# A change to a kernel

A Trainium2 kernel in raw Bass. Each change is traced through the code before it is run; then its result is given, and at the end why.

## The inputs

From the reference program:

~~~python
kernel_name = 'mk_decoder_preln_d4_seqx_r8_21dc7b'
~~~

The reference program's inputs, by name, type and shape:

~~~text
x: float32 [2, 512, 128]
ctx_768: float32 [2, 77, 96]
mask_BxS2_bf1: bool [2, 77]
mask_BxS2_bk0: bool [2, 77]
L0_attn_c_attn_kernel: float32 [384, 128]
L0_attn_c_attn_bias: float32 [384]
L0_attn_c_proj_kernel: float32 [128, 128]
L0_attn_c_proj_bias: float32 [128]
L0_xattn_g_norm: float32 [128]
L0_xattn_null_kv: float32 [2, 64]
L0_xattn_Wq: float32 [128, 1024]
L0_xattn_Wkv: float32 [96, 2048]
L0_xattn_Wout: float32 [1024, 128]
L0_xattn_g_out: float32 [128]
L0_ffn_Wr: float32 [128, 8]
L0_ffn_br: float32 [8]
L0_ffn_W1: float32 [8, 128, 512]
L0_ffn_b1: float32 [8, 512]
L0_ffn_W2: float32 [8, 512, 128]
L0_ffn_b2: float32 [8, 128]
L1_attn_Wq: float32 [128, 16, 64]
L1_attn_Wkv_down: float32 [128, 32]
L1_attn_Wk_up: float32 [32, 16, 64]
L1_attn_Wv_up: float32 [32, 16, 64]
L1_attn_Wout: float32 [16, 64, 128]
L1_xattn_ln_x_g: float32 [96]
L1_xattn_ln_x_b: float32 [96]
L1_xattn_ln_l_g: float32 [128]
L1_xattn_ln_l_b: float32 [128]
L1_xattn_qn_g: float32 [64]
L1_xattn_kn_g: float32 [64]
L1_xattn_Wq: float32 [128, 128]
L1_xattn_Wkv: float32 [256, 96]
L1_xattn_Wlkv: float32 [256, 128]
L1_xattn_Wo: float32 [128, 128]
L1_xattn_bo: float32 [128]
L1_ffn_w_gate: int32 [384, 128]
L1_ffn_w_up: int32 [384, 128]
L1_ffn_w_down: int32 [128, 384]
L2_attn_w_qkv: float32 [384, 128]
L2_attn_w_proj: float32 [128, 128]
L2_attn_b_proj: float32 [128]
L2_xattn_Wq: float32 [128, 128]
L2_xattn_bq: float32 [128]
L2_xattn_Wk: float32 [96, 128]
L2_xattn_bk: float32 [128]
L2_xattn_Wv: float32 [96, 128]
L2_xattn_bv: float32 [128]
L2_xattn_Wo: float32 [128, 128]
L2_xattn_bo: float32 [128]
L2_ffn_norm_weight: float32 [128]
L2_ffn_router_weight: float32 [16, 128]
L2_ffn_router_bias: float32 [16]
L2_ffn_fc1_weight: float32 [16, 512, 128]
L2_ffn_fc1_bias: float32 [16, 512]
L2_ffn_fc2_weight: float32 [16, 128, 512]
L2_ffn_fc2_bias: float32 [16, 128]
L3_attn_conv_w: float32 [128, 4]
L3_attn_Wq: float32 [128, 64]
L3_attn_Wkg: float32 [128, 64]
L3_attn_Wv: float32 [128, 128]
L3_attn_Wg: float32 [128, 128]
L3_attn_bg: float32 [128]
L3_attn_Wout: float32 [128, 128]
L3_attn_aug_balance: float32 [64]
L3_xattn_w_q: float32 [128, 128]
L3_xattn_b_q: float32 [128]
L3_xattn_w_k: float32 [96, 128]
L3_xattn_b_k: float32 [128]
L3_xattn_w_v: float32 [96, 128]
L3_xattn_b_v: float32 [128]
L3_xattn_w_o: float32 [128, 128]
L3_xattn_b_o: float32 [128]
L3_ffn_Wq: float32 [16, 128, 64]
L3_ffn_Wk: float32 [16, 128, 64]
L3_ffn_Wv: float32 [16, 8, 128, 64]
L3_ffn_Wo: float32 [16, 8, 64, 128]
L3_ffn_Wsel_v: float32 [16, 8, 128]
L3_ffn_Wsel_o: float32 [16, 8, 128]
L3_ffn_ln1_g: float32 [128]
L3_ffn_ln1_b: float32 [128]
L3_ffn_ln2_g: float32 [128]
L3_ffn_ln2_b: float32 [128]
L3_ffn_W1: float32 [128, 512]
L3_ffn_b1: float32 [512]
L3_ffn_W2: float32 [512, 128]
L3_ffn_b2: float32 [128]
~~~

## The kernel

This version passes the check below. Parts that the changes do not touch are left out, as marked.

~~~python
from contextlib import ExitStack
import numpy as np
import concourse.bass as bass
import concourse.mybir as mybir
from concourse.alu_op_type import AluOpType as ALU
ACT = mybir.ActivationFunctionType
AX = mybir.AxisListType
F32 = mybir.dt.float32
BF16 = mybir.dt.bfloat16
I32 = mybir.dt.int32
U8 = mybir.dt.uint8
U32 = mybir.dt.uint32
P = 128
B, S = 2, 512
T = B * S
NT = T // P
NQ = S // P
SC, DC = 77, 96
H = 16
BIG = 3.0e38
LAG = 3
# ... lines 22 to 36 left out
        self.before_scores, self.after = before_scores or {}, after or {}
# ... lines 38 to 47 left out
        self.eng, self.sem, self.n = eng, sem, 0
    def done(self, instruction):
        instruction.then_inc(self.sem, 1)
        self.n = self.n + 1
        self.eng.wait_ge(self.sem, self.n)
def item(m, name, bank, times=1):
# ... lines 54 to 56 left out
    bank, base = m.items[name]
# ... lines 58 to 61 left out
def read(m, eng, name, k=0):
    bank, base = m.items[name]
    eng.wait_ge(m.filled[bank], base + k + 1)
    return m.ps[bank]
def emptied(m, name):
    return m.emptied[m.items[name][0]]
def copied(m, eng, name, k=0):
    bank, base = m.items[name]
    eng.wait_ge(m.emptied[bank], base + k + 1)
# ... lines 71 to 74 left out
        last = nc.vector.bn_stats(m.stats[:, t, :], tile(t))
    m.dve.done(last)
    for t in tiles:
        last = nc.vector.bn_aggr(m.moments[:, t, :], m.stats[:, t, :])
# ... lines 79 to 100 left out
        last = nc.vector.scalar_tensor_tensor(m.xn[:, t, :], tile(t), m.moments[:, t, 0:1], gain, ALU.subtract, ALU.mult)
# ... lines 102 to 105 left out
        last = nc.vector.scalar_tensor_tensor(dst(t), m.xn[:, t, :], m.rstd[:, t:t + 1], added(t), ALU.mult, ALU.add)
# ... lines 107 to 113 left out
IDLE_BANK = 3
def keep_busy(nc, m, n, bank=IDLE_BANK):
    for _ in range(n):
        nc.tensor.matmul(m.ps[bank][:, 0:P], m.ident[:, :], m.ident[:, :], start=True, stop=True, skip_group_check=True)
def busy_through_norm(nc, pe, m, norm, first, second, third=4):
# ... lines 119 to 127 left out
        bank = fill(m, pe, f"{name}{j}")
# ... lines 129 to 131 left out
def turn_scalar(nc, act, m, name, scale=1.0, bias=0.0):
    for j in range(2):
        bank = read(m, act, f"{name}{j}")
        nc.scalar.activation(m.xn_t[:, j * S:(j + 1) * S], bank[:, :], ACT.Identity, bias=bias,
                             scale=scale).then_inc(emptied(m, f"{name}{j}"), 1)
# ... lines 137 to 142 left out
def attend_tensor(nc, pe, m, a, before=None):
    for k in range(a.steps if a else LAG + NQ):
# ... lines 145 to 166 left out
        g, part = divmod(k - LAG, group_steps)
# ... lines 168 to 175 left out
def attend_vector(nc, dve, m, a, before=None):
    for k in range(a.steps if a else VECTOR_TAKES):
# ... lines 178 to 184 left out
        if c:
            dve.wait_ge(m.exp_done, c.n0 + j + 1)
            nc.vector.reciprocal(m.rsum[:, j % 4:j % 4 + 1], m.sum[:, j % 4:j % 4 + 1]).then_inc(m.rsum_ready, 1)
# ... lines 188 to 193 left out
def attend_scalar(nc, act, m, a, before=None):
# ... lines 195 to 242 left out
        for bank in range(len(T_BANKS)):
# ... lines 244 to 248 left out
def turn_bank(pe, m, use):
    bank, uses, _ = use
    wait(pe, m.quad_taken[bank], uses)
    return m.ps[T_BANKS[bank]]
def turn_filled(eng, m, use):
    bank, _, count = use
# ... lines 255 to 266 left out
def quad_tensor(nc, pe, m, a, q, k, values, q_ready, v_ready, project):
    quad_scores(nc, pe, m, a, 0, (0, 1), q, k, q_ready)
    for i in range(SETS + 2):
# ... lines 270 to 284 left out
        if 0 <= n < SETS:
            b, j, qt = quad_set(n)
            group, first = n // a.group_sets, n % a.group_sets == 0
# ... lines 288 to 311 left out
    bank = turn_filled(eng, m, a.turn[n, kt])
# ... lines 313 to 339 left out
def quad_gpsimd(nc, pool, m, a, groups, shares, output):
    first = m.inverted0[a.name]
    for group in range(groups):
        one = shares(group)
        pool.wait_ge(m.quad_inverted, first + group + 1)
# ... lines 345 to 348 left out
        bank, uses, _ = a.share[group]
        pool.wait_ge(m.quad_taken[bank], uses + 1)
        copied(m, pool, f"{a.name}o{group}")
        to = output(group)
        nc.gpsimd.tensor_tensor(to, to, m.quad_times[:, group % 2, :], ALU.mult).then_inc(m.quad_scaled, 1)
def quad_vector(nc, dve, m, a, invert, before=None):
# ... lines 355 to 363 left out
        if before and i in before:
# ... lines 365 to 417 left out
        bank = fill(m, pe, f"{name}{j}")
# ... lines 419 to 430 left out
        bank = read(m, dve, f"{name}{j}")
        last = nc.vector.tensor_tensor(x[:, 4 * j:4 * j + 4, :], x[:, 4 * j:4 * j + 4, :],
                                       bank[:, :].rearrange("p (t d) -> p t d", d=P), ALU.add)
# ... lines 434 to 437 left out
def l0_attn_scalar(nc, act, m):
# ... lines 439 to 446 left out
    def take_output(b):
        bank = read(m, act, f"l0ao{b}")
        nc.scalar.activation(m.o_t[:, b * S:(b + 1) * S], bank[:, :], ACT.Copy).then_inc(emptied(m, f"l0ao{b}"), 1)
# ... lines 450 to 453 left out
    norm_to_turn(nc, dve, m, begun=False)
# ... lines 455 to 461 left out
        bank = read(m, dve, f"l0v{j}")
# ... lines 463 to 480 left out
XP_BUFFERS = 4
# ... lines 482 to 507 left out
def cross_vector(nc, dve, m, a):
    nk = a.nk
    view = lambda ap: ap.rearrange("p (g h k) -> p g h k", g=2, k=nk)
    spread = lambda ap: ap.rearrange("p (g h o) -> p g h o", g=2, o=1).broadcast_to([P, 2, 4, nk])
    lag = 2 if a.clip else 1
    for k in range(XSTEPS + lag):
        if k < XSTEPS:
# ... lines 515 to 517 left out
            to = view(m.xp[:, k % XP_BUFFERS, 0:8 * nk])
            largest = m.xmax[:, k % 2, :].rearrange("p (g h) -> p g h", g=2)
            if a.clip:
                m.dve.done(nc.vector.tensor_scalar(to, scores, a.clip, -a.clip, ALU.min, ALU.max))
                wait(dve, m.negmax_ready, a.s0 + k - 1)
                nc.vector.tensor_reduce(largest, to, AX.X, ALU.max).then_inc(m.xmax_ready, 1)
            else:
                m.dve.done(nc.vector.tensor_reduce(largest, scores, AX.X, ALU.max))
                nc.vector.tensor_tensor(to, scores, spread(m.xmax[:, k % 2, :]), ALU.subtract).then_inc(m.negmax_ready, 1)
        j = k - lag
        if j >= 0:
# ... lines 529 to 533 left out
            nc.vector.reciprocal(m.xrsum[:, j % 2, :], sums).then_inc(m.rsum_ready, 1)
def cross_scalar(nc, act, m, a, units=cross_units()):
    nk = a.nk
    for k in range(XSTEPS + 2):
        if k < XSTEPS:
            act.wait_ge(m.negmax_ready, a.s0 + k + 1)
            pr = m.xp[:, k % XP_BUFFERS, 0:8 * nk]
            nc.scalar.activation(pr, pr, ACT.Exp).then_inc(m.exp_done, 1)
        j = k - 2
        if j >= 0:
# ... lines 544 to 547 left out
            nc.scalar.activation(m.xpt[0:nk, half, :, qt * P:(qt + 1) * P],
                                 m.psum[0:nk, 4:6, :].rearrange("p g (h q) -> p (g h) q", q=P),
                                 ACT.Copy).then_inc(m.cross_taken, 1)
# ... lines 551 to 567 left out
        bank = fill(m, pe, f"{name}{j}")
# ... lines 569 to 575 left out
        bank = fill(m, pe, f"{turn}{j}")
# ... lines 577 to 580 left out
def copy_out_scalar(nc, act, m, name, dst, scale=1.0, bias=0.0):
    for j in range(2):
        bank = read(m, act, f"{name}{j}")
# ... lines 584 to 594 left out
        bank = fill(m, pe, f"l0xk{g}")
# ... lines 596 to 599 left out
        bank = fill(m, pe, f"l0xv{n}")
# ... lines 601 to 607 left out
        bank = fill(m, pe, f"l0xq{n}")
# ... lines 609 to 628 left out
        bank = fill(m, pe, name)
# ... lines 630 to 641 left out
def l0_cross_scalar(nc, act, m):
# ... lines 643 to 646 left out
    for g in range(NPAIR):
        bank = read(m, act, f"l0xk{g}")
        nc.scalar.activation(m.keys_own[:, :, g * nk:g * nk + SC], bank[:, 0:B * SC].rearrange("p (b k) -> p b k", k=SC),
                             ACT.Copy).then_inc(emptied(m, f"l0xk{g}"), 1)
    for n in range(2 * B):
        b, j = divmod(n, 2)
        bank = read(m, act, f"l0xv{n}")
        nc.scalar.activation(m.context_v[0:SC, b, j * S:(j + 1) * S], bank[0:SC, :], ACT.Copy).then_inc(emptied(m, f"l0xv{n}"), 1)
    turn_scalar(nc, act, m, "l0xn", scale=w["g_norm"])
    for g in range(NPAIR):
        bank = read(m, act, f"l0xq{2 * g}")
        nc.scalar.activation(m.wide[:, g, 0:S], bank[:, :], ACT.Copy,
                             scale=64 ** -0.5).then_inc(emptied(m, f"l0xq{2 * g}"), 1)
    a.unit_done = lambda eng, b, half, qt: read(m, eng, f"l0xo{(b * 2 + half) * 4 + 3}") if qt == 0 else None
    def take_values(n):
        b, half, i = cross_units()[n]
        bank = read(m, act, f"l0xo{n}")
        nc.scalar.activation(m.wide[:, 4 * half + i, b * S:(b + 1) * S], bank[:, :], ACT.Copy).then_inc(emptied(m, f"l0xo{n}"), 1)
    first = NQ + 3
# ... lines 666 to 685 left out
        bank = read(m, dve, f"l0xq{2 * g + 1}")
# ... lines 687 to 743 left out
    bank = fill(m, pe, "l0fr")
    for t in range(NT):
        last = nc.tensor.matmul(bank[:, t * E0:(t + 1) * E0], m.xn_t[:, t * P:(t + 1) * P], w["wr"], start=True, stop=True)
# ... lines 747 to 789 left out
def l0_ffn_scalar(nc, act, m):
# ... lines 791 to 794 left out
    nc.scalar.activation(m.gates[:, :, :], m.gates[:, :, :], ACT.Exp).then_inc(m.router_exp, 1)
    h0 = m.h0["l0f"]
    def one_pass(i):
        for k in range(16):
            s, fc = k // 8, k // 2 % 4
            if isinstance(i, int) and k == GATES_BEHIND:
                for j in range(2):
                    bank = read(m, act, f"l0fg{j}")
                    nc.scalar.activation(m.gate_t[0:E0, j * S:(j + 1) * S], bank[0:E0, :],
                                         ACT.Copy).then_inc(emptied(m, f"l0fg{j}"), 1)
# ... lines 805 to 818 left out
    bank = read(m, dve, "l0fr")
# ... lines 820 to 862 left out
def l1_attn_tensor(nc, pe, m):
    w, a = m.w["l1a"], m.quad["l1a"]
    pe.wait_ge(m.loaded["l1a"], 16)
    bank = fill(m, pe, "l1aa0")
    for h in range(H):
        last = nc.tensor.matmul(bank[:, h * LATENT:(h + 1) * LATENT], w["wq"][0:64, h * P:(h + 1) * P],
                                w["wk_up"][0:64, h * LATENT:(h + 1) * LATENT], start=True, stop=True)
    last.then_inc(filled(m, "l1aa0"), 1)
    bank = fill(m, pe, "l1aw0")
    for h in range(H):
        r, g = divmod(h, GROUP)
        last = nc.tensor.matmul(bank[32 * g:32 * g + 32, r * P:(r + 1) * P], w["wv_up"][0:64, h * LATENT:(h + 1) * LATENT],
                                w["wo"][0:64, h * P:(h + 1) * P], start=True, stop=True, skip_group_check=True)
# ... lines 876 to 880 left out
        bank = fill(m, pe, f"l1al{j}")
        nc.tensor.matmul(bank[:, :], w["down"], m.xn_t[:, j * S:(j + 1) * S], start=True,
                         stop=True).then_inc(filled(m, f"l1al{j}"), 1)
    bank = fill(m, pe, "l1at0")
    for t in range(NT):
        last = nc.tensor.matmul(bank[:, t * LATENT:(t + 1) * LATENT], m.xn_t[:, t * P:(t + 1) * P], w["down"][:, 0:LATENT],
                                start=True, stop=True)
# ... lines 888 to 895 left out
    def q_ready(pe, b, j, qt):
        group = GROUP * b + j
        if qt == 0 and group:
            bank, uses, _ = a.ahead[group]
# ... lines 900 to 910 left out
def l1_attn_scalar(nc, act, m):
    a = m.quad["l1a"]
    bank = read(m, act, "l1aa0")
    nc.scalar.activation(m.lat_q, bank, ACT.Copy, scale=64 ** -0.5).then_inc(emptied(m, "l1aa0"), 1)
    bank = read(m, act, "l1aw0")
    nc.scalar.activation(m.lat_out, bank, ACT.Copy).then_inc(emptied(m, "l1aw0"), 1)
    turn_scalar(nc, act, m, "l1an")
    for j in range(2):
        bank = read(m, act, f"l1al{j}")
        nc.scalar.activation(m.latent_t[:, j * S:(j + 1) * S], bank, ACT.Copy).then_inc(emptied(m, f"l1al{j}"), 1)
    bank = read(m, act, "l1aq0")
    nc.scalar.activation(m.latent_q[:, 0, 0:S], bank, ACT.Copy).then_inc(emptied(m, "l1aq0"), 1)
    def take_output(group):
        b, r = divmod(group, GROUP)
        bank = read(m, act, f"l1ao{group}")
        nc.scalar.activation(m.wide[:, r, b * S:(b + 1) * S], bank, ACT.Copy).then_inc(emptied(m, f"l1ao{group}"), 1)
    def take_ahead(group):
        b, r = divmod(group, GROUP)
        bank = turn_filled(act, m, a.ahead[group])
        nc.scalar.activation(m.latent_q[:, r, b * S:(b + 1) * S], bank, ACT.Copy).then_inc(
# ... lines 931 to 936 left out
    bank = read(m, dve, "l1at0")
# ... lines 938 to 968 left out
    bank = fill(m, pe, "l1xc0")
    for b in range(B):
        last = nc.tensor.transpose(bank[0:DC, b * SC:(b + 1) * SC], m.context[:, b, :], m.ident[0:SC, 0:SC])
# ... lines 972 to 974 left out
        bank = fill(m, pe, f"l1xd{b}")
# ... lines 976 to 985 left out
    bank = fill(m, pe, "l1xct0")
    for b in range(B):
        last = nc.tensor.transpose(bank[:, b * SC:(b + 1) * SC], m.context_kv[0:SC, b, 0:P], m.ident[0:SC, 0:SC])
# ... lines 989 to 1031 left out
def l1_cross_scalar(nc, act, m):
# ... lines 1033 to 1036 left out
    for name, dst in (("l1xq", m.q_tok), ("l1xk", m.k_tok), ("l1xv", m.v)):
        for j in range(2):
            bank = read(m, act, f"{name}{j}")
            nc.scalar.activation(dst[:, 4 * j:4 * j + 4, :], bank[:, :].rearrange("p (t d) -> p t d", d=P),
                                 ACT.Copy).then_inc(emptied(m, f"{name}{j}"), 1)
    bank = read(m, act, "l1xc0")
    nc.scalar.activation(m.context_norm_t[0:DC, :], bank[0:DC, 0:B * SC], ACT.Copy).then_inc(emptied(m, "l1xc0"), 1)
    for b in range(B):
        bank = read(m, act, f"l1xd{b}")
        nc.scalar.activation(m.context_kv[0:SC, b, :], bank[0:SC, 0:2 * P], ACT.Copy).then_inc(emptied(m, f"l1xd{b}"), 1)
    act.wait_ge(m.rms_ready, 1)
    nc.scalar.activation(m.rms[:, :], m.rms[:, :], ACT.Sqrt).then_inc(m.rms_inverted, 1)
    for j in range(2):
        bank = read(m, act, f"l1xqt{j}")
        nc.scalar.activation(m.q_t[:, j * S:(j + 1) * S], bank[:, :], ACT.Copy,
                             scale=w["qn_g"]).then_inc(emptied(m, f"l1xqt{j}"), 1)
    for j in range(2):
        bank = read(m, act, f"l1xkt{j}")
        for h in range(2):
            own = slice(64 * h, 64 * h + 64)
            last = nc.scalar.activation(m.pair_k[own, 0, h, j * S:(j + 1) * S], bank[own, :], ACT.Copy,
                                        scale=w["kn_g"][own, :])
        last.then_inc(emptied(m, f"l1xkt{j}"), 1)
    bank = read(m, act, "l1xct0")
    for h in range(2):
        own = slice(64 * h, 64 * h + 64)
        last = nc.scalar.activation(m.pair_k[own, 1, h, 0:B * SC], bank[own, 0:B * SC], ACT.Copy, scale=w["kn_g"][own, :])
    last.then_inc(emptied(m, "l1xct0"), 1)
    s0, x0, units = m.steps0["l1x"], m.cross0["l1x"], l1_cross_units()
    for k in range(XSTEPS + 2):
# ... lines 1067 to 1072 left out
        if j >= 0:
            b, h, qt = units[j]
            act.wait_ge(m.turned_ready, s0 + j + 1)
            nc.scalar.activation(m.pt[:, 2 * b + h, :, qt * P:(qt + 1) * P],
                                 turned_of(m, j).rearrange("p (b q) -> p b q", q=P), ACT.Copy).then_inc(m.cross_taken, 1)
# ... lines 1078 to 1083 left out
def l1_cross_vector(nc, dve, m):
# ... lines 1085 to 1089 left out
        last = nc.vector.bn_stats(m.stats[0:SC, b, :], m.context[:, b, :])
    d.done(last)
    for b in range(B):
        last = nc.vector.bn_aggr(m.moments[0:SC, b, :], m.stats[0:SC, b, :])
# ... lines 1094 to 1098 left out
        last = nc.vector.tensor_scalar(m.context[:, b, :], m.context[:, b, :], m.moments[0:SC, b, 0:1], m.rstd[0:SC, b:b + 1],
                                       ALU.subtract, ALU.mult)
# ... lines 1101 to 1117 left out
    nc.vector.reciprocal(m.rms[:, :], m.rms[:, :]).then_inc(m.rms_ready, 1)
# ... lines 1119 to 1121 left out
    spread = lambda ap, n: ap.rearrange("p (t o) -> p t o", o=1).broadcast_to([ap.shape[0], n, 64])
# ... lines 1123 to 1129 left out
    for k in range(XSTEPS + 3):
# ... lines 1131 to 1140 left out
        if 0 <= j < XSTEPS:
            dve.wait_ge(m.exp_done, s0 + j + 1)
            nc.vector.reciprocal(m.rsum[:, j % 4:j % 4 + 1], m.sum[:, j % 4:j % 4 + 1]).then_inc(m.rsum_ready, 1)
# ... lines 1144 to 1157 left out
def l1_ffn_tensor(nc, pe, m):
# ... lines 1159 to 1163 left out
    part = lambda what, c: m.cast_w[:, what * F1 + c * P:what * F1 + (c + 1) * P]
# ... lines 1165 to 1181 left out
def l1_ffn_scalar(nc, act, m):
    act.wait_ge(m.ints_in, 16)
    act.wait_ge(m.stage_done, 5)
    nc.scalar.activation(m.cast_w, m.ints[:, :], ACT.Copy, scale=float(INT_SCALE)).then_inc(m.ints_cast, 1)
# ... lines 1186 to 1216 left out
        bank = fill(m, pe, f"l2ao{b}") if qt == 0 else m.ps[6 + b]
# ... lines 1218 to 1228 left out
def l2_attn_scalar(nc, act, m):
    turn_scalar(nc, act, m, "l2an")
    for name, dst, scale in (("l2aq", m.q_t, float(np.float32(1.0) / np.sqrt(np.float32(P // H)))), ("l2ak", m.k_t, 1.0)):
        for j in range(2):
            bank = read(m, act, f"{name}{j}")
            nc.scalar.activation(dst[:, j * S:(j + 1) * S], bank[:, :], ACT.Copy,
                                 scale=scale).then_inc(emptied(m, f"{name}{j}"), 1)
    for j in range(2):
        bank = read(m, act, f"l2av{j}")
        nc.scalar.activation(m.v[:, 4 * j:4 * j + 4, :], bank[:, :].rearrange("p (t d) -> p t d", d=P),
                             ACT.Copy).then_inc(emptied(m, f"l2av{j}"), 1)
# ... lines 1240 to 1243 left out
    for b in range(B):
        bank = read(m, act, f"l2ao{b}")
        nc.scalar.activation(m.o_t[:, b * S:(b + 1) * S].rearrange("p (h q) -> p q h", q=NQ),
                             bank[:, :].rearrange("p (q h) -> p q h", q=NQ), ACT.Copy).then_inc(emptied(m, f"l2ao{b}"), 1)
# ... lines 1248 to 1260 left out
def narrow_vector(nc, dve, m, a, stage):
    nk, d = a.nk, m.dve
    for k in range(XSTEPS + 6):
        if k < XSTEPS:
# ... lines 1265 to 1267 left out
            to = m.xp[:, k % XP_BUFFERS, 0:8 * nk].rearrange("p (g h k) -> p g h k", g=2, k=nk)
            largest = m.xmax[:, k % 2, :].rearrange("p (g h) -> p g h", g=2)
            if a.clip:
                d.done(nc.vector.tensor_scalar(to, scores, a.clip, -a.clip, ALU.min, ALU.max))
                wait(dve, m.negmax_ready, a.s0 + k - 1)
                nc.vector.tensor_reduce(largest, to, AX.X, ALU.max).then_inc(m.xmax_ready, 1)
            else:
                d.done(nc.vector.tensor_reduce(largest, scores, AX.X, ALU.max))
                spread = m.xmax[:, k % 2, :].rearrange("p (g h o) -> p g h o", g=2, o=1).broadcast_to([P, 2, 4, nk])
                nc.vector.tensor_tensor(to, scores, spread, ALU.subtract).then_inc(m.negmax_ready, 1)
# ... lines 1278 to 1286 left out
def narrow_cross(stage, clip=None):
# ... lines 1288 to 1291 left out
    def tensor(nc, pe, m):
        w = start(m)
        pe.wait_ge(m.loaded[stage], 16)
        bank = fill(m, pe, f"{stage}k0")
        nc.tensor.matmul(bank[:, 0:B * SC], w["wk"][0:DC, :], m.context_t[0:DC, :], start=True,
                         stop=True).then_inc(filled(m, f"{stage}k0"), 1)
        bank = fill(m, pe, f"{stage}v0")
# ... lines 1299 to 1314 left out
        for k in range(XSTEPS + 5):
# ... lines 1316 to 1337 left out
            if n >= 0 and n % 2 == 1:
                b, _, qt = units[n]
# ... lines 1340 to 1372 left out
        bank = read(m, act, f"{stage}k0")
# ... lines 1374 to 1384 left out
    def vector(nc, dve, m):
# ... lines 1386 to 1396 left out
        bank = read(m, dve, f"{stage}v0")
# ... lines 1398 to 1402 left out
        if clip:
            d.done(nc.vector.tensor_tensor(m.numbers[:, :], m.numbers[:, :], m.numbers[:, :], ALU.is_equal))
            nc.vector.tensor_reduce(m.number[:, 0:1], m.numbers[:, :], AX.X, ALU.min).then_inc(m.sums_are_numbers, 1)
# ... lines 1406 to 1408 left out
            nc.vector.engine_nop().then_inc(emptied(m, f"{stage}g0"), 1)
            nc.vector.engine_nop().then_inc(m.sums_are_numbers, 1)
# ... lines 1411 to 1458 left out
    bank = fill(m, pe, "l2fr0")
    for c in range(4):
        last = nc.tensor.matmul(bank[32 * c:32 * c + 32, 0:QUARTER], w["router"], m.xn_t[:, c * QUARTER:(c + 1) * QUARTER],
                                start=True, stop=True)
    last.then_inc(filled(m, "l2fr0"), 1)
    copied(m, pe, "l2fr0")
    bank = fill(m, pe, "l2fl0")
    for half in range(2):
        at = slice(half * P, (half + 1) * P)
        last = nc.tensor.transpose(bank[:, at], m.logits[:, at], m.ident[:, :])
# ... lines 1469 to 1471 left out
    bank = fill(m, pe, "l2fp0")
# ... lines 1473 to 1476 left out
    bank = fill(m, pe, "l2fc0")
    count_to(nc, m, bank, m.level_bf)
    for t in range(NT):
        last = nc.tensor.matmul(bank[:, P:P + E2], m.ones_sq[:, :], m.above_bf[:, t, :], start=False, stop=t == NT - 1,
                                skip_group_check=True)
# ... lines 1482 to 1484 left out
    bank = fill(m, pe, "l2fd0")
# ... lines 1486 to 1530 left out
        bank = fill(m, pe, f"l2fy{j}")
# ... lines 1532 to 1537 left out
    last = nc.tensor.matmul(bank[:, 0:P], m.up_to[:, :], mask[:, :, :].rearrange("p t e -> p (t e)"), start=True, stop=False,
                            skip_group_check=True)
    for t in range(NT - 1):
        rest = NT - 1 - t
        last = nc.tensor.matmul(bank[:, (t + 1) * E2:P].rearrange("p (n e) -> p n e", e=E2), m.ones_sq[:, :],
                                mask[:, t:t + 1, :].broadcast_to([P, rest, E2]), start=False, stop=t == NT - 2,
                                skip_group_check=True)
    return last
def l2_ffn_scalar(nc, act, m):
# ... lines 1547 to 1553 left out
    nc.scalar.activation(m.token_logits[:, :, :].rearrange("p (c h) e -> p c h e", h=2),
                         bank[:, 0:2 * P].rearrange("p (h c e) -> p c h e", h=2, c=4)[:, :, :, 0:E2], ACT.Copy).then_inc(emptied(m, "l2fl0"), 1)
    act.wait_ge(m.router_less_max, 2)
    nc.scalar.activation(m.probs16[:, :, :], m.probs16[:, :, :], ACT.Exp).then_inc(m.router_exp, 1)
    for j in range(2):
        bank = read(m, act, f"l2fx{j}")
        nc.scalar.activation(m.chosen_t[:, j * S:(j + 1) * S], bank, ACT.Copy).then_inc(emptied(m, f"l2fx{j}"), 1)
# ... lines 1561 to 1573 left out
def l2_ffn_vector(nc, dve, m):
# ... lines 1575 to 1606 left out
    nc.vector.tensor_tensor(m.level_bf[:, :, :], logits, each(bank[:, 0:E2]), ALU.is_equal)
    d.done(nc.vector.tensor_tensor(m.above_bf[:, :, :], logits, each(bank[:, 0:E2]), ALU.is_gt))
    nc.vector.engine_nop().then_inc(emptied(m, "l2fp0"), 1)
    nc.vector.engine_nop().then_inc(m.masks_ready, 1)
    d.done(nc.vector.tensor_reduce(m.per_token[:, 1, :], logits, AX.X, ALU.max))
    d.done(nc.vector.tensor_tensor(probs, logits, last16(m.per_token[:, 1, :]), ALU.subtract))
    nc.vector.engine_nop().then_inc(m.router_less_max, 2)
# ... lines 1614 to 1625 left out
    for t in range(NT):
        shape = [P, E2, CAP]
        nc.vector.tensor_tensor(m.wide[:, t, :].rearrange("p (e s) -> p e s", s=CAP),
                                w["one_to_cap"].rearrange("p (o s) -> p o s", o=1).broadcast_to(shape),
                                m.place[:, t, :].rearrange("p (e o) -> p e o", o=1).broadcast_to(shape),
                                ALU.is_equal).then_inc(m.chosen_ready, 1)
    dve.wait_ge(m.router_exp, 2)
    d.done(nc.vector.tensor_reduce(m.per_token[:, 2, :], probs, AX.X, ALU.add))
    d.done(nc.vector.reciprocal(m.per_token[:, 3, :], m.per_token[:, 2, :]))
# ... lines 1635 to 1638 left out
    d.done(nc.vector.tensor_reduce(m.per_token[:, 0, :], m.place[:, :, :], AX.X, ALU.add))
    d.done(nc.vector.tensor_scalar(m.per_token[:, 1, :], m.per_token[:, 0, :], 0.0, None, ALU.is_le))
    d.done(nc.vector.tensor_tensor(m.per_token[:, 0, :], m.per_token[:, 0, :], m.per_token[:, 1, :], ALU.add))
    d.done(nc.vector.reciprocal(m.per_token[:, 1, :], m.per_token[:, 0, :]))
# ... lines 1643 to 1679 left out
        split = lambda ap: ap.rearrange("p (e s) -> p e s", s=CAP)
        nc.gpsimd.tensor_tensor(split(m.weighted[:, t, :]), split(m.wide[:, t, :]),
                                m.place[:, t, :].rearrange("p (e o) -> p e o", o=1).broadcast_to(shape),
                                ALU.mult).then_inc(m.weighted_ready, 1)
# ... lines 1684 to 1690 stand in the diff
    t = ap.shape[1]
    return ap.rearrange("p t (h o) -> p t h o", o=1).broadcast_to([P, t, H, width])
def l3_attn_tensor(nc, pe, m):
    w = m.w["l3a"]
# ... lines 1695 to 1704 left out
    keep_busy(nc, m, 12)
# ... lines 1706 to 1708 left out
def l3_attn_scalar(nc, act, m):
# ... lines 1710 to 1714 left out
    for t in range(NT):
        bank = read(m, act, f"l3ap{t}")
        nc.scalar.activation(m.wide[:, t, 0:QKVG], bank[:, 0:QKVG], ACT.Copy).then_inc(emptied(m, f"l3ap{t}"), 1)
    decay = m.gla["decay"]
    act.wait_ge(m.gate_size_ready, 2)
    nc.scalar.activation(decay, decay, ACT.Exp, scale=-1.0).then_inc(m.gla_exp, 1)
# ... lines 1721 to 1723 left out
    nc.scalar.activation(decay, decay, ACT.Exp, scale=1.0 / 16.0).then_inc(m.gla_exp, 1)
# ... lines 1725 to 1731 left out
def l3_attn_vector(nc, dve, m):
    w, d, g = m.w["l3a"], m.dve, m.gla
    tt, ts, stt = nc.vector.tensor_tensor, nc.vector.tensor_scalar, nc.vector.scalar_tensor_tensor
# ... lines 1735 to 1739 left out
    ts(y[:, 0:S], m.xn_t[:, 0:S], taps(1), None, ALU.mult).then_inc(m.conv_ready, 1)
    d.done(ts(e[:, 0:S], m.xn_t[:, 0:S], taps(2), None, ALU.mult))
# ... lines 1742 to 1744 left out
    for j in range(2):
# ... lines 1746 to 1748 left out
        d.done(ts(k[:, half], gate[:, half], -1.0, None, ALU.mult))
        tt(decay[:, half], gate[:, half], k[:, half], ALU.max).then_inc(m.gate_size_ready, 1)
    dve.wait_ge(m.gate_size_ready, 2)
    d.done(ts(k, gate, 0.0, None, ALU.min))
    d.done(tt(qk, q, over_tiles(w["aug_balance"]), ALU.mult))
    dve.wait_ge(m.gla_exp, 2)
    tt(decay, k, decay, ALU.subtract).then_inc(m.decay_ready, 1)
    dve.wait_ge(m.gla_exp, 3)
    ts(k, decay, -1.0, 1.0, ALU.mult, ALU.add).then_inc(m.keys_ready, 1)
    dve.wait_ge(m.keys_ready, 1)
    own, augs = m.place[:, :, :], m.probs16[:, :, :]
    d.done(tt(qk, qk, k, ALU.mult))
    d.done(nc.vector.tensor_reduce(augs, per_head(qk, DK), AX.X, ALU.add))
    tt(per_head(g["aug"], DV), over_head(augs, DV), per_head(v, DV), ALU.mult).then_inc(m.aug_ready, 1)
    d.done(stt(qk, q, DK ** -0.5, k, ALU.mult, ALU.mult))
    d.done(nc.vector.tensor_reduce(own, per_head(qk, DK), AX.X, ALU.add))
    o, second = g["o"], slice(NQ, NT)
    d.done(tt(per_head(o, DV), over_head(own, DV), per_head(v, DV), ALU.mult))
    dve.wait_ge(m.past_ready, 6)
    d.done(tt(o[:, second], o[:, second], g["tmp"][:, second], ALU.add))
    dve.wait_ge(m.sig_aug_ready, 1)
    d.done(tt(o, o, g["aug"], ALU.add))
    total, var = m.place[:, :, :], m.probs16[:, :, :]
    d.done(nc.vector.tensor_reduce(total, per_head(o, DV), AX.X, ALU.add))
    stt(per_head(o, DV), over_head(total, DV), -1.0 / DV, per_head(o, DV), ALU.mult, ALU.add).then_inc(m.centred, 1)
    dve.wait_ge(m.centred, 1)
    d.done(tt(g["tmp"], o, o, ALU.mult))
    d.done(nc.vector.tensor_reduce(var, per_head(g["tmp"], DV), AX.X, ALU.add))
    d.done(ts(var, var, 1.0 / DV, 1e-5, ALU.mult, ALU.add))
    nc.vector.reciprocal(var, var).then_inc(m.head_var_ready, 1)
# ... lines 1779 to 1786 left out
def l3_attn_gpsimd(nc, pool, m):
    w, g = m.w["l3a"], m.gla
    tt = nc.gpsimd.tensor_tensor
    norm_gpsimd(nc, pool, m)
    pool.wait_ge(m.loaded["l3a"], 16)
    for j in range(2):
        for t in range(NQ):
            copied(m, pool, f"l3ap{NQ * j + t}")
        part = g["g"][:, NQ * j:NQ * j + NQ]
        tt(part, part, w["bg"].rearrange("p (o n) -> p o n", o=1).broadcast_to([P, NQ, P]), ALU.add).then_inc(m.gla_biased, 1)
    second = slice(NQ, NT)
    pool.wait_ge(m.keys_ready, 1)
    past, both = m.gla_past[:, :, :], m.v[:, 0:2, :].rearrange("p a (b n) -> p (a b) n", n=H * DK)
    tt(both, g["q"][:, second], g["decay"][:, second], ALU.mult).then_inc(m.past_ready, 1)
    pool.wait_ge(m.past_ready, 1)
    tt(both, both, g["k"][:, 0:NQ], ALU.mult).then_inc(m.past_ready, 1)
# ... lines 1803 to 1805 left out
    tt(halved, pairs[:, :, :, 0:2], pairs[:, :, :, 2:4], ALU.add).then_inc(m.past_ready, 1)
    pool.wait_ge(m.past_ready, 3)
    tt(past.rearrange("p t (h o) -> p t h o", o=1), halved[:, :, :, 0:1], halved[:, :, :, 1:2], ALU.add).then_inc(
# ... lines 1809 to 1812 left out
    tt(per_head(g["tmp"][:, second], DV), over_head(past, DV), per_head(g["v"][:, 0:NQ], DV), ALU.mult).then_inc(
        m.past_ready, 1)
    pool.wait_ge(m.sig_g_ready, 1)
    tt(g["sig_g"], g["sig_g"], g["g"], ALU.mult).then_inc(m.gla_gated, 1)
    pool.wait_ge(m.gla_gated, 1)
    pool.wait_ge(m.centred, 1)
    tt(g["aug"], g["o"], g["sig_g"], ALU.mult).then_inc(m.gla_gated, 1)
# ... lines 1820 to 1850 left out
def duo_bank(pe, m, use):
    bank, uses, _ = use
    wait(pe, m.duo_taken[bank], uses)
    return m.ps[T_BANKS_3[bank]]
def duo_filled(eng, m, use):
    bank, _, count = use
# ... lines 1857 to 1873 left out
def duo_tensor(nc, pe, m):
    a = m.duo
    duo_scores(nc, pe, m, 0)
    for i in range(DUOS + 2):
# ... lines 1878 to 1889 left out
        if 0 <= n < DUOS:
# ... lines 1891 to 1897 left out
            for e in range(2):
                bank, uses, _ = a.turn[n, e]
# ... lines 1900 to 1927 left out
def duo_scalar(nc, act, m):
    a = m.duo
    def copy(out, in_):
        return nc.scalar.activation(out, in_, ACT.Copy)
    for i in range(DUOS + 3):
        if i < DUOS:
# ... lines 1934 to 1936 left out
            for e in range(2):
                act.wait_ge(m.duo_negmax, 2 * i + e + 1)
                nc.scalar.activation(m.p[:, 2 * (i % 2) + e, :], m.ps[2 * (i % 2) + e], ACT.Exp,
# ... lines 1940 to 1948 left out
        if a.projects(i - 1):
# ... lines 1950 to 1954 left out
            act.sem_inc(m.duo_taken[a.ahead[r, what, j][0]], 1)
# ... lines 1956 to 1959 left out
def duo_vector(nc, dve, m):
    a, w = m.duo, m.w["l3f"]
    dve.wait_ge(m.pick_exp, 4)
    dve.wait_ge(m.mixed_added, MIXES * NPAIR // 2)
    choosing = (step for j in range(2)
                for step in choose_two(nc, dve, m, m.pick_o[:, 4 * j:4 * j + 4, :], m.pick_hot[:, 0, 4 * j:4 * j + 4, :],
                                       m.pick_hot[:, 1, 4 * j:4 * j + 4, :], m.pick_best[:, :, 64 * j:64 * j + 64],
                                       w["falling"]))
    def maxima(n):
        for e in range(2):
            dve.wait_ge(m.duo_scores, 2 * n + e + 1)
            nc.vector.tensor_reduce(m.duo_max[:, n % 2, e:e + 1], m.ps[2 * (n % 2) + e], AX.X, ALU.max,
                                    negate=True).then_inc(m.duo_negmax, 1)
    maxima(0)
    for i in range(DUOS + 3):
# ... lines 1975 to 1978 left out
            maxima(i + 1)
        next(choosing, None)
        if i in PARTS_AT:
            out_gates(nc, dve, m, PARTS_AT.index(i))
# ... lines 1983 to 2004 stand in the diff
        d.done(reduce(rank, experts(hot), AX.X, ALU.max))
# ... lines 2006 to 2017 stand in the diff
    heads = slice(4 * q, 4 * q + 4)
    gates = m.pick_o[:, :, 32 * q:32 * q + 32].rearrange("p t (h e) -> p t h e", e=E3)
    dve.wait_ge(m.duo_exp, 2 * 2 * B * NQ * (q + 1))
    d.done(nc.vector.reciprocal(m.quad_share[:, :, :, heads], m.quad_sum[:, :, :, heads]))
# ... lines 2022 to 2061 left out
def l3_ffn_sync(nc, sp, m, dram):
# ... lines 2063 to 2079 left out
    for j in range(2):
        bank, uses, _ = m.duo.gates[j]
# ... lines 2082 to 2102 left out
def l3_ffn_tensor(nc, pe, m):
# ... lines 2104 to 2108 left out
    for n in range(4):
        bank = fill(m, pe, f"l3fs{n}")
# ... lines 2111 to 2114 left out
        last.then_inc(filled(m, f"l3fs{n}"), 1)
    pe.wait_ge(m.pair_weights_in, 16)
    for what in range(2):
        for j in range(2):
            bank = fill(m, pe, f"l3fq{2 * what + j}")
# ... lines 2120 to 2129 stand in the diff
                         start=True, stop=True).then_inc(m.mixed_ready, 1)
        if second_pair(n):
            what, j = second_pair(n)
            bank = fill(m, pe, f"l3fk{2 * what + j}")
            nc.tensor.matmul(bank, duo_weights(m, 1, what), m.xn_t[:, j * S:(j + 1) * S], start=True,
# ... lines 2135 to 2174 left out
    turn_back_tensor(nc, pe, m, "l3fu", "l3fw")
def picked(m, n):
    what, j = divmod(n, 2)
    return (m.pick_v, m.pick_o)[what][:, 4 * j:4 * j + 4, :]
def l3_ffn_scalar(nc, act, m, dram):
    w = m.w["l3f"]
# ... lines 2181 to 2189 stand in the diff
            nc.scalar.activation(duo_raw(m, what, j), bank, ACT.Copy).then_inc(m.raw_ready, 1)
            act.wait_ge(m.raw_ready, 2 * what + j + 1)
            act.sem_inc(emptied(m, f"l3fq{2 * what + j}"), 1)
    act.wait_ge(m.value_gates_ready, 1)
    mixed = m.pick_tmp.rearrange("p (n d e) -> p n d e", d=64, e=E3)
    for n in range(3, MIXES * NPAIR, 4):
        pair, t, h = mix_of(n)
        act.wait_ge(m.mixed_ready, n + 1)
        mix_slot_wait(act, m, n)
        for e in range(E3):
            one = (2 * pair + h) * E3 + e
            last = nc.scalar.activation(mixed[:, 3, :, e], m.ps[n % MIX_BANKS].rearrange("p (d e) -> p d e", e=E3)[:, :, e],
                                        ACT.Copy, scale=m.pick_v[:, t, one:one + 1])
        last.then_inc(m.mixed_by_act, 1)
        if second_pair(n - 3):
# ... lines 2205 to 2207 left out
            nc.scalar.activation(duo_raw(m, what, j), bank, ACT.Copy).then_inc(m.raw_ready, 1)
            act.wait_ge(m.raw_ready, 4 + 2 * what + j + 1)
            act.sem_inc(emptied(m, f"l3fk{2 * what + j}"), 1)
    duo_scalar(nc, act, m)
    for r in range(2, NPAIR):
        act.wait_ge(m.spread_used, SPREADS * (r - 1))
        act.dma_start(m.slots[:, r % 2, 0:E3 * P], dram["s_l3o"][r]).then_inc(m.slot_in[r % 2], 16)
        if r == 2:
            for j in range(2):
                act.wait_ge(m.late_gates, j + 1)
                nc.scalar.activation(m.gate_rows[0:P // 2, 1, j * S:(j + 1) * S], m.ps[4 + j][0:P // 2, :],
                                     ACT.Copy).then_inc(m.late_gates_taken, 1)
# ... lines 2220 to 2228 left out
            m.hidden_read, 1)
    copy_out_scalar(nc, act, m, "l3fu", m.y_t)
def l3_ffn_vector(nc, dve, m):
    w, d = m.w["l3f"], m.dve
# ... lines 2233 to 2250 stand in the diff
    by_feature = lambda ap: ap.rearrange("p (d e) -> p d e", e=E3)
    def gather(n):
        pair, t, h = mix_of(n)
        gated_wait(dve, m, n)
        reduce(m.wide[:, pair, t * P + 64 * h:t * P + 64 * h + 64], by_feature(mixed[:, n % 4, :]), AX.X,
               ALU.add).then_inc(m.mixed_gated, 1)
    for n in range(MIXES * NPAIR):
        if n % 4 != 3:
# ... lines 2259 to 2261 left out
            gate = m.pick_v[:, t, (2 * pair + h) * E3:(2 * pair + h + 1) * E3]
            tt(by_feature(mixed[:, n % 4, :]), by_feature(m.ps[n % MIX_BANKS]),
# ... lines 2264 to 2270 left out
    for k in range(NPAIR * SPREADS):
# ... lines 2272 to 2274 left out
        tt(m.gated[:, k % 4, :], m.spread_rows[u % ROW_BUFFERS][:, b * S:(b + 1) * S], m.wide[:, u // E3, b * S:(b + 1) * S],
# ... lines 2276 to 2280 left out
    d.done(tt(m.q_tok, m.xn[:, :, :], over_tiles(w["b2"]), ALU.add))
    d.done(tt(m.x[:, :, :], m.x[:, :, :], over_tiles(w["ln2_b"]), ALU.add))
# ... lines 2283 to 2295 left out
            last.then_inc(ready, 1)
    if not ready:
        m.dve.done(last)
def l3_ffn_gpsimd(nc, pool, m):
    pool.wait_ge(m.stage_done, 11)
    for what in range(2):
        nc.gpsimd.memset(duo_turned_raw(m, what), 0.0).then_inc(m.turned_zero, 1)
    norm_gpsimd(nc, pool, m)
    pool.wait_ge(m.loaded["l3f"], 16)
    duo_rope(nc, pool, m, 0)
    mixed = m.pick_tmp.rearrange("p (n d e) -> p n d e", d=64, e=E3)
    fours = [m.pick_first[:, 256 * u:256 * u + 256].rearrange("p (d e) -> p d e", e=4) for u in range(2)]
    twos = [m.pick_first[:, 512 + 128 * u:512 + 128 * u + 128].rearrange("p (d e) -> p d e", e=2) for u in range(2)]
    add = nc.gpsimd.tensor_tensor
    for n in range(1, MIXES * NPAIR, 2):
        u, done = n // 2 % 2, n - 1
# ... lines 2312 to 2320 left out
        to = m.wide[:, pair, t * P + 64 * h:t * P + 64 * h + 64].rearrange("p (d e) -> p d e", e=1)
        add(to, twos[u][:, :, 0:1], twos[u][:, :, 1:2], ALU.add).then_inc(m.mixed_added, 1)
    for r in range(1, NPAIR):
        duo_rope(nc, pool, m, r)
    for _ in range(2):
        norm_gpsimd(nc, pool, m)
def plan(m):
# ... lines 2328 to 2388 left out
    run("l3fs", 4)
# ... lines 2390 to 2412 left out
def build(nc, shapes, dram, out):
    m = Core()
    with ExitStack() as ctx:
        def sb(name, shape, dt=F32):
            return ctx.enter_context(nc.sbuf_tensor(name, shape, dt))
        def sem(name):
            return ctx.enter_context(nc.semaphore(name))
        m.psum = ctx.enter_context(nc.psum_tensor("psum", [P, 8, S], F32))
# ... lines 2421 to 2505 left out
        m.pick_v = m.p[:, 0:2, :].rearrange("p a (t g) -> p (a t) g", g=P)
        m.pick_o = sb("pick_o", [P, NT, P])
        m.pick_best = sb("pick_best", [P, 3, NT * H])
        flat = m.pt[:, :, :, :].rearrange("p a b s -> p (a b s)")
        m.pick_tmp, m.pick_first = flat[:, 2048:4096], flat[:, 4096:6144]
        m.pick_hot = m.pick_tmp.rearrange("p (n t g) -> p n t g", n=2, g=P)
# ... lines 2512 to 2542 left out
        widths = [sum(n for _, n in parts) for parts in shapes.values()]
# ... lines 2544 to 2546 left out
        for stage, parts in shapes.items():
            width = sum(n for _, n in parts)
# ... lines 2549 to 2569 left out
        m.sig_g_ready = sem("sig_g_ready")
        m.sig_aug_ready = sem("sig_aug_ready")
        m.centred = sem("centred")
        m.gla_gated = sem("gla_gated")
        m.gla_exp = sem("gla_exp")
# ... lines 2575 to 2581 stand in the diff
        m.mixed_ready = sem("mixed_ready")
        m.mixed_by_dve = sem("mixed_by_dve")
        m.mixed_by_act = sem("mixed_by_act")
        m.mixed_gated = sem("mixed_gated")
        m.mixed_halved = sem("mixed_halved")
# ... lines 2587 to 2610 left out
        m.value_gates_ready = sem("value_gates_ready")
# ... lines 2612 to 2675 left out
        def _(sp):
# ... lines 2677 to 2698 left out
        def _(pool):
# ... lines 2700 to 2706 left out
        def _(act):
            act.wait_ge(m.consts_in, 16 * m.n_consts)
            nc.scalar.activation(m.ident_bf[:, :], m.ident[:, :], ACT.Copy).then_inc(m.consts_cast, 1)
            nc.scalar.activation(m.future_bf[:, :], m.wide[:, 2, 0:P], ACT.Copy).then_inc(m.consts_cast, 1)
# ... lines 2711 to 2713 left out
        def _(dve):
            m.dve = Chain(dve, ctx.enter_context(nc.semaphore("vector_chain")))
            dve.wait_ge(m.consts_in, 16 * m.n_consts)
            for stage in STAGES:
                stage[3](nc, dve, m)
                dve.sem_inc(m.stage_done, 1)
        @block.tensor
        def _(pe):
# ... lines 2722 to 2858 left out
~~~

## The check

Each version is built for the chip and then run in the instruction-level simulator with its race detector on. The run must end, and the outputs must be finite and agree with the reference within bounds. A version can fail by a data race, a semaphore race, a deadlock, NaN or inf, wrong values, a read of memory that it has not written, or a refusal by the build. The simulator fills memory that was never written with NaN and refuses most reads of bytes that still belong to an earlier tile.

## Change 1, to the kernel above

~~~diff
--- before.py
+++ after.py
@@ -1684,7 +1684,7 @@
 DK, DV = 4, 8
 QKVG = 2 * H * DK + 2 * P
 TAPS = 4
-FAR = -87.0
+MOST = 6.0e37
 def per_head(ap, width):
     return ap.rearrange("p t (h d) -> p t h d", d=width)
 def over_head(ap, width):
@@ -1983,22 +1983,25 @@
     out_gates(nc, dve, m, GROUPS3 - 1)
     copied(m, dve, f"l3fo{NPAIR * B - 1}")
 PARTS_AT = (36, 40, 52)
-def choose_two(nc, dve, m, u, first, second, best, falling):
+def choose_two(nc, dve, m, u, first, second, best, falling, least=None, last=None, begun=False):
     d, tt, reduce = m.dve, nc.vector.tensor_tensor, nc.vector.tensor_reduce
     experts = lambda ap: ap.rearrange("p t (h e) -> p (t h) e", e=E3)
     shape = [P, best.shape[2], E3]
     spread = lambda ap: ap.rearrange("p (h o) -> p h o", o=1).broadcast_to(shape)
     falling = falling.rearrange("p (o e) -> p o e", o=1).broadcast_to(shape)
     rank = best[:, 2, :]
-    d.done(nc.vector.tensor_scalar(u, u, 1.0, None, ALU.add))
-    yield
+    least = best[:, 0:2, :] if least is None else least
+    last = second if last is None else last
+    if not begun:
+        d.done(nc.vector.tensor_scalar(u, u, MOST, 1.0, ALU.min, ALU.add))
+        yield
     for n, hot in enumerate((first, second)):
         if n:
             d.done(nc.vector.scalar_tensor_tensor(u, first, BIG, u, ALU.mult, ALU.max))
             yield
-        d.done(reduce(best[:, n, :], experts(u), AX.X, ALU.min))
+        d.done(reduce(least[:, n, :], experts(u), AX.X, ALU.min))
         yield
-        d.done(tt(experts(hot), experts(u), spread(best[:, n, :]), ALU.is_equal))
+        d.done(tt(experts(hot), experts(u), spread(least[:, n, :]), ALU.is_equal))
         yield
         d.done(tt(experts(hot), experts(hot), falling, ALU.mult))
         yield
@@ -2006,12 +2009,12 @@
         yield
         d.done(tt(experts(hot), experts(hot), spread(rank), ALU.is_equal))
         yield
-    d.done(nc.vector.reciprocal(best[:, 0:2, :], best[:, 0:2, :]))
+    d.done(nc.vector.reciprocal(best[:, 0:2, :], least))
     yield
-    for n, hot in enumerate((first, second)):
-        d.done(tt(experts(hot), experts(hot), spread(best[:, n, :]), ALU.mult))
+    for n, (hot, to) in enumerate(((first, first), (second, last))):
+        d.done(tt(experts(to), experts(hot), spread(best[:, n, :]), ALU.mult))
         yield
-    d.done(tt(u, first, second, ALU.add))
+    d.done(tt(u, first, last, ALU.add))
     yield
 def out_gates(nc, dve, m, q):
     d = m.dve
@@ -2120,10 +2123,13 @@
             nc.tensor.matmul(bank, duo_weights(m, 0, what), m.xn_t[:, j * S:(j + 1) * S], start=True,
                              stop=True).then_inc(filled(m, f"l3fq{2 * what + j}"), 1)
     g0 = m.slot0["l3v"]
+    keep_busy(nc, m, 52, 0)
     for n in range(MIXES * NPAIR):
         pair, t, h = mix_of(n)
         if n % MIXES == 0:
             pe.wait_ge(m.slot_in[pair % 2], 16 * (g0 + pair // 2 + 1))
+        if n == 1:
+            pe.wait_ge(m.value_gates_ready, 1)
         if n >= MIX_BANKS:
             gated_wait(pe, m, n - MIX_BANKS)
         nc.tensor.matmul(m.ps[n % MIX_BANKS], m.xn_t[:, t * P:(t + 1) * P], m.slots[:, pair % 2, h * S:(h + 1) * S],
@@ -2181,9 +2187,10 @@
     act.wait_ge(m.loaded["l3f"], 16)
     turn_scalar(nc, act, m, "l3fn")
     for n in range(4):
-        act.wait_ge(m.pick_ready, n + 1)
-        part = picked(m, n)
-        nc.scalar.activation(part, part, ACT.Exp, scale=-1.0).then_inc(m.pick_exp, 1)
+        bank = read(m, act, f"l3fs{n}")
+        nc.scalar.activation(picked(m, n), bank.rearrange("p (t g) -> p t g", g=P), ACT.Exp, scale=-1.0).then_inc(m.pick_exp, 1)
+        act.wait_ge(m.pick_exp, n + 1)
+        act.sem_inc(emptied(m, f"l3fs{n}"), 1)
     for what in range(2):
         for j in range(2):
             bank = read(m, act, f"l3fq{2 * what + j}")
@@ -2233,18 +2240,15 @@
     tt, ts, reduce = nc.vector.tensor_tensor, nc.vector.tensor_scalar, nc.vector.tensor_reduce
     dve.wait_ge(m.loaded["l3f"], 16)
     norm_to_turn(nc, dve, m)
-    def clamp(n):
-        bank = read(m, dve, f"l3fs{n}")
-        ts(picked(m, n), bank.rearrange("p (t g) -> p t g", g=P), FAR, None, ALU.max).then_inc(emptied(m, f"l3fs{n}"), 1)
-        copied(m, dve, f"l3fs{n}")
-        nc.vector.engine_nop().then_inc(m.pick_ready, 1)
-    for n in range(3):
-        clamp(n)
-    dve.wait_ge(m.pick_exp, 2)
-    choosing = choose_two(nc, dve, m, m.pick_v[:, :, :], m.pick_hot[:, 0], m.pick_hot[:, 1], m.pick_best, w["falling"])
-    next(choosing)
-    clamp(3)
-    for _ in choosing:
+    bank_pair = lambda b: m.psum[:, b:b + 2, :].rearrange("p a s -> p (a s)").rearrange("p (t g) -> p t g", g=P)
+    least = m.ps[1][:, 0:2 * NT * H].rearrange("p (n h) -> p n h", n=2)
+    for j in range(2):
+        dve.wait_ge(m.pick_exp, j + 1)
+        part = picked(m, j)
+        last = ts(part, part, MOST, 1.0, ALU.min, ALU.add)
+    d.done(last)
+    for _ in choose_two(nc, dve, m, m.pick_v[:, :, :], bank_pair(2), bank_pair(4), m.pick_best, w["falling"], least,
+                        m.pick_hot[:, 1], True):
         pass
     nc.vector.engine_nop().then_inc(m.value_gates_ready, 1)
     mixed = m.pick_tmp.rearrange("p (n s) -> p n s", s=S)
@@ -2575,7 +2579,6 @@
         m.head_var_ready = sem("head_var_ready")
         m.head_rstd_ready = sem("head_rstd_ready")
         m.pick_exp = sem("pick_exp")
-        m.pick_ready = sem("pick_ready")
         m.out_gates_ready = sem("out_gates_ready")
         m.late_gates = sem("late_gates")
         m.late_gates_taken = sem("late_gates_taken")
~~~

### Trace

1. The diff, hunk by hunk.
 - `FAR` is replaced by `MOST = 6.0e37`.
 - `choose_two` gains `least`, `last` and `begun`. The minima may live in `least`, the second product goes to `last`, and the first step becomes min with `MOST`, then add 1.
 - Tensor queue: `keep_busy(nc, m, 52, 0)` writes bank 0, and mix n=1 waits `value_gates_ready` >= 1.
 - Scalar queue: Exp reads the `l3fs{n}` bank directly into `picked(m, n)`, increments `pick_exp`, waits for it and increments `emptied`.
 - Vector queue: `clamp` goes. `pick_v` is clamped in two parts, then `choose_two` runs with hot masks in banks 2-3 and 4-5, `least` in bank 1 and `last` in `pick_hot[:, 1]`.
 - Semaphore `pick_ready` goes.

2. Arithmetic of the clamp. Before, max(x, -87) followed by Exp(-x) gave at most about 6.0e37. Now Exp(-x) may reach inf for x below about -88.7, and `ALU.min` with 6.0e37 brings it back before the +1. Could BIG lose to it? `first * BIG` is 3.0e38, above 6.0e37, so the chosen expert is excluded on the second round. `pick_o` has no clamp of its own left, but `duo_vector` calls `choose_two` without `begun`, so its first step clamps. Values match within rounding.

3. Operand shapes. `m.psum[:, 2:4, :]` is [128, 2, 512], flattened to 1024 and split to [128, 8, 128]. `experts` merges t (step 128) and h (step 8, E3 = 8 since 16 heads fill 128) into [128, 128, 8], contiguous. `least` is `m.ps[1][:, 0:256]` as [128, 2, 128]; NT*H = 128, so 1 KiB of the 2 KiB bank. `best[:, 0:2, :]` has the same shape for the reciprocal. For the duo call, `best` is [128, 3, 64] and default `least` is its own first two rows, as before.

4. Does an instruction take two PSUM tensor inputs, which the Trainium skill's PSUM page says reads the second as zeros? Round n=0:
 - reduce: `u` (SBUF) to `least` (PSUM).
 - is_equal: `u` SBUF, `least` PSUM.
 - `hot` times `falling`: PSUM with SBUF weights.
 - reduce to `rank`: one PSUM input.
 - is_equal with `rank`: PSUM with SBUF `best[:, 2]`.
 Between rounds: `first` PSUM, `u` SBUF. Afterwards: reciprocal has one input; product of `first` with `best` is PSUM with SBUF; product of `second` with `best` goes to SBUF `pick_hot[:, 1]`; the last sum is `first` PSUM with `last` SBUF. That is exactly why `last` exists: with `second` the sum would take two PSUM tensors. Every instruction has at most one. All writes are fp32.

5. Are the new PSUM bytes written before being read? `least[:, 0]` is written by the first reduce, `hot` in full by is_equal, and `least[:, 1]` in the second round before the reciprocal. Each step is under `d.done`, so reads after writes on the vector queue are waited for. `pick_hot[:, 1]` is written before the sum. No gap here.

6. The two-part clamp: j=0 waits `pick_exp` >= 1 and handles tiles 0-3; j=1 waits >= 2 and handles tiles 4-7. `d.done(last)` covers the second. The first is earlier on the same strict FIFO queue, so the increment of the later instruction follows both. The reduce then reads complete `u`.

7. Semaphores of the bank hand-back. For n=0: `read` waits `filled`, Exp increments `pick_exp` to 1, the scalar queue waits 1, then `sem_inc` on `emptied`. The wait makes the sequencer increment follow the engine's completion. n=3 reaches 4, which `duo_vector` still awaits with `pick_exp, 4`. The only printed incrementer is the scalar queue. The turn of `l3fn` before and `l3fq` after are also emptied by scalar, so successive uses are ordered. `pick_ready` has no printed user left.

8. Moving the first writer of `pick_v` and `pick_o` from vector to scalar: could earlier readers of `m.p` still be active? Exp n=0 needs `l3fs0` filled, which needs `xn_t` turned, which needs the vector norm of the residual after the attention stage. Earlier vector work is behind that, and the gpsimd attention products feed that residual. The removed vector ordering is replaced by this chain.

9. Can banks 1-5 belong to another engine while vector uses them? The plan's banks for `l3fs` and `l3fq` are left out. Evidence from the printed loop: mix n=0 up to n=MIX_BANKS-1 writes `m.ps[n % MIX_BANKS]` with no wait on any `emptied`. In the passing code the scalar reads of `l3fq` could still be running then, so those names must lie outside the mix banks. The same holds for the last `l3fs` uses unless a refill of `l3fq` passes on their release. `l3fk` is filled during mixing too, so it also needs separate banks. Whether MIX_BANKS covers all of 1-5 is not printed; the first half of the eight banks is certainly plausible, and nothing printed contradicts six.

10. Earlier tensor writes to bank 3 (idle matmuls during the norm): vector's first mask write follows `pick_exp` >= 2, hence `l3fs1` filled, and matmuls complete in program order. Those idle writes are finished. Scalar reads of earlier stages precede Exp on its FIFO.

11. Mix against choosing. Mix n=0 and the 52 idle matmuls write bank 0; vector touches banks 1-5. Mix n=1 waits for `value_gates_ready`, incremented by the nop after the last `d.done`, and all later mixes queue behind it. So bank 1 and banks 2-5 are released first. Idle matmuls in bank 0 precede mix 0 on the same queue; both use `start=True`, and the vector read of mix 0 waits for its own `mixed_ready`. Any earlier reader of bank 0 had to be finished for mix 0 already, save that mix 0 also waits a slot DMA; the `l3fs` and `xn_t` chain gives the earlier stage's order without it.

12. Deadlock: vector needs `pick_exp` 2, scalar needs `l3fs0` and `l3fs1`, and tensor issues those before its new wait. Scalar's `l3fq` copies also find their fills issued before it. No part of choosing needs mix 0. In the duo generator the number of yields is unchanged, so the `PARTS_AT` timing stays.

13. Weighing: arithmetic, operand rules, counters and the order of queues close. The riskiest access is the vector mask write to banks 2-5 while scalar may read `l3fs2` or `l3fs3`; it rests on those names being outside the mix banks, and towards tensor it is closed by `pe.wait_ge(m.value_gates_ready, 1)` at n=1. The forecast is a pass, with the unprinted bank plan as the remaining doubt.

Verdict before the run: it passes the check (chance of passing: 80 in 100).

### Result

The version produced NaN or inf.

~~~text
NonfiniteError: dt.float32@psum_set+3072:[[4096, 128], [1, 512]]_acted has 1895 nonfinite elements, 2.89154052734375%
~~~

## Trying a fix

The message names a PSUM view with offset 3072 in rows of 4096. With 512 columns a bank that is bank 6, and the suffix likely marks an activation's output. 1895 of 128 * 512 elements is its 2.89 percent. The change removed the vector max with `FAR`, so `Exp` with `scale=-1.0` now takes raw `l3fs` scores; a score below about -88.7 overflows to inf. Step 2 of the trace relies on `ALU.min` with `MOST`, but that runs after `Exp` has already produced the inf the check refuses. A repair has to bound the score before `Exp`, for all four banks, since `pick_o` takes the same path. Clamping each bank in place keeps `Exp` reading PSUM and the new mask placement; `pick_ready` must order clamp before `Exp`.

~~~diff
--- before.py
+++ after.py
@@ -1686,4 +1686,5 @@
 TAPS = 4
 MOST = 6.0e37
+FAR = -87.0
 def per_head(ap, width):
     return ap.rearrange("p t (h d) -> p t h d", d=width)
@@ -2189,4 +2190,5 @@
     for n in range(4):
         bank = read(m, act, f"l3fs{n}")
+        act.wait_ge(m.pick_ready, n + 1)
         nc.scalar.activation(picked(m, n), bank.rearrange("p (t g) -> p t g", g=P), ACT.Exp, scale=-1.0).then_inc(m.pick_exp, 1)
         act.wait_ge(m.pick_exp, n + 1)
@@ -2243,4 +2245,7 @@
     bank_pair = lambda b: m.psum[:, b:b + 2, :].rearrange("p a s -> p (a s)").rearrange("p (t g) -> p t g", g=P)
     least = m.ps[1][:, 0:2 * NT * H].rearrange("p (n h) -> p n h", n=2)
+    for n in range(4):
+        bank = read(m, dve, f"l3fs{n}")
+        ts(bank, bank, FAR, None, ALU.max).then_inc(m.pick_ready, 1)
     for j in range(2):
         dve.wait_ge(m.pick_exp, j + 1)
@@ -2580,4 +2585,5 @@
         m.head_rstd_ready = sem("head_rstd_ready")
         m.pick_exp = sem("pick_exp")
+        m.pick_ready = sem("pick_ready")
         m.out_gates_ready = sem("out_gates_ready")
         m.late_gates = sem("late_gates")
~~~

`Exp` now sees at least -87, so it stays near 6.1e37. Each `Exp` waits for its clamp, and the bank is released only after that `Exp`, so a refill follows both accesses. Clamp n needs nothing beyond earlier `Exp` releases, so no wait circle forms. The restored semaphore fitted before. The remaining doubt is the unprinted bank plan: masks in banks 2-5 could meet late `l3fs` reads, and a fault there would have been hidden by the first stop. Chance of passing: 83 in 100.

The patched version passed the check.

The pass confirms that bounding the scores before `Exp` removes the inf; the patched version was not run on a chip. It is a cure, and the PSUM masks stay. Given up are an `Exp` independent of the vector queue and a choosing that can start before `l3fs2` and `l3fs3` are filled. "All four banks" means four uses; their banks are unprinted. The later `MOST` bounds are no longer needed against inf.

## Why change 1 failed

The deciding rule is the check's own: a version fails by NaN or inf, and this run shows that an activation's result counts even when a later instruction would remove it. Before the change, `ts` with `FAR` and `ALU.max` in `clamp` kept every such result finite. By the code, a chip would probably lose nothing (not run): min turns inf into 6.0e37 before any comparison or reciprocal.

The trace in hindsight. Step 2 saw that Exp could reach inf, but closed on the final values. It assumed that only what later instructions consume counts.

The printed code gave both signs: the passing kernel bounded the scores ahead of the Exp, and the change itself added a `MOST` bound that guards against an inf only if the Exp can produce one. Step 13 then listed "arithmetic" as closed and ranked bank sharing as the main risk.

That doubt was no fault in the patched version, which passed with the masks in `bank_pair(2)` and `bank_pair(4)` and with `least` in bank 1. In the failing version the masks could be written before `l3fs2` and `l3fs3` were filled; whether that is safe rests on the bank plan, which is left out. The other counts in the trace, such as the yields of `choose_two` and the `pick_exp` values, hold for the failing version.

To carry over. When a bound is moved from the input of an Exp to its output, compute the largest unbounded result against the fp32 maximum, and treat an inf written by the activation as a failure of this check even if the next instruction removes it.
